# A change to a kernel

A Trainium2 kernel in Tile. Each change is traced through the code before it is run; then its result is given, and at the end why.

## The inputs

The reference program's inputs, by name, type and shape:

~~~text
x: float32 [16, 128, 512]
ctx_512: float32 [16, 128, 128]
L0_ffn_gate_weight: float32 [32, 512]
L0_ffn_e_bias: float32 [32]
L0_ffn_w1: float32 [32, 256, 512]
L0_ffn_w2: float32 [32, 512, 256]
L0_ffn_w3: float32 [32, 256, 512]
L0_ffn_shared_w1: float32 [256, 512]
L0_ffn_shared_w2: float32 [512, 256]
L0_ffn_shared_w3: float32 [256, 512]
~~~

## The kernel

This version passes the check below. Parts that the changes do not touch are left out, as marked.

~~~python
from contextlib import ExitStack, nullcontext
import concourse.bass as bass
import concourse.tile as tile
from concourse import mybir
from concourse.bass import ts
from concourse.masks import make_identity
from concourse._compat import with_exitstack
F32 = mybir.dt.float32
F16 = mybir.dt.float16
I32 = mybir.dt.int32
AF = mybir.ActivationFunctionType
ALU = mybir.AluOpType
AX = mybir.AxisListType
PSUM = bass.MemoryType.PSUM
DRAM = bass.MemoryType.DRAM
P = 128
EPS = 1e-5
HD = 16
G = 4
# ... lines 20 to 24 left out
NW = 3
ROOM = [704, 660, 640, 628, 616, 608, 604, 600, 596, 584, 580, 560, 544, 540, 540, 536]
ROOM += [528, 520, 512, 512, 508, 500, 496, 492, 488, 480, 480, 472, 464, 460, 448, 440]
CAPS = (
    [704, 672] + [640] * 3 + [608] * 6 + [576] + [544] * 6 + [512] * 7 + [480] * 5 + [448] * 2
)
ORDER = [18, 0, 11, 1, 29, 2, 3, 4]
ORDER += [r for k in range(6) for r in (5 + k, 12 + k)]
ORDER += [*range(19, 29), 30, 31]
# ... lines 34 to 37 left out
def tile_xattn_moe(
    ctx: ExitStack,
# ... lines 40 to 52 left out
):
    nc = tc.nc
    B, S, D = x.shape
    E, _, ND, I = w1.shape
    NI = I // P
    KV = D // HD // G
    NT = B
    NTB = NT // 4
    TB = 512
    GE = E // NG
    begins = [sum(CAPS[r] for r in ORDER[:k]) for k in range(E + 1)]
    begin_of = {r: begins[k] for k, r in enumerate(ORDER)}
    NS = begins[E] // P
    const = ctx.enter_context(tc.tile_pool(name="const", bufs=1))
    x_only = ctx.enter_context(ExitStack())
    xpool = x_only.enter_context(tc.tile_pool(name="xp", bufs=1, side="right"))
    xtp = ctx.enter_context(tc.tile_pool(name="xt", bufs=1))
    xnp = ctx.enter_context(tc.tile_pool(name="xnp", bufs=3))
# ... lines 71 to 78 stand in the diff
        nc.vector.bn_stats(st, xs[b])
        nc.vector.bn_aggr(mv[:, norm[b], :], st)
    def layernorm_rstd(first, n, eng=nc.vector):
        ve = xnp.tile([P, B], F32, tag="ve", name="ve")[:, 0:n]
        eng.tensor_scalar(ve, mv[:, first : first + n, 1], EPS, None, ALU.add)
        r = xnp.tile([P, B], I32, tag="r", name="r")[:, 0:n]
        eng.tensor_scalar(
            r, ve.bitcast(I32), -0.5, float(0x5F1FFFF9), ALU.mult, ALU.add
# ... lines 87 to 89 left out
        to = rstd[:, first : first + n]
        c1, c2 = 0.703952253, 0.703952253 * 2.38924456
        if eng is nc.vector:
            z = xnp.tile([P, B], F32, tag="z", name="z")[:, 0:n]
            eng.scalar_tensor_tensor(h, r, -c1, r, ALU.mult, ALU.mult)
# ... lines 95 to 99 left out
            eng.scalar_tensor_tensor(to, h, 1.875, r, ALU.add, ALU.mult)
        else:
# ... lines 102 to 104 left out
            eng.tensor_scalar(h, h, -c1, c2, ALU.mult, ALU.add)
# ... lines 106 to 111 left out
            eng.tensor_tensor(to, h, r, ALU.mult)
    def normalized(out, of, b, norm, eng=nc.vector):
        n = norm[b]
        eng.tensor_scalar(out, of, mv[:, n, 0:1], rstd[:, n : n + 1], ALU.subtract, ALU.mult)
    def normalized_T(b, dst, ps_tr):
        xn = xnp.tile([P, D], F32, tag="xn2", name="xn", bufs=4)
        normalized(xn, xs[b], b, FIRST)
        tr = ps_tr.tile([P, ND, P], F32, tag="tr", name="tr")
        for k in range(ND):
            nc.tensor.transpose(tr[:, k, :], xn[:, ts(k, P)], ident)
# ... lines 122 to 128 stand in the diff
    FIRST = [*range(12), *range(15, 18), 21]
    SECOND = [*range(12, 15), *range(18, 21), *range(22, 2 * B)]
    logits = const.tile([P, NT, E], F32, name="logits")
    gw = const.tile([P, ND, E], F32, name="gw")
    eb = const.tile([P, E], F32, name="eb")
    sup = const.tile([P, 2, ND, I], F32, name="sup")
    sdn = const.tile([P, NI, D], F32, name="sdn")
    rows = dram.tile([NT * P, D + E], F32, name="rows")
    not_small = const.tile([1, 1], I32, name="not_small")
    token = const.tile([P, NS], I32, name="token")
# ... lines 139 to 143 left out
    def iota(shape, pattern, mult, dtype, name, base=0):
        i = ints.tile(shape, I32, tag="i", name="i")
        nc.gpsimd.iota(i, pattern, base=base, channel_multiplier=mult)
        f = rc.tile(shape, dtype, name=name)
        nc.gpsimd.tensor_copy(f, i)
        return f
    def fixed(shape, dtype, name, value):
        t = rc.tile(shape, dtype, name=name)
# ... lines 152 to 160 left out
    in_order = ctx.enter_context(ExitStack())
    in_order.enter_context(tc.manual_schedule(engines=ORDERED))
# ... lines 163 to 167 left out
    ints = ctx.enter_context(tc.tile_pool(name="ints", bufs=2))
    slot_r = iota([P, P], [[1, P]], 0, F16, "slot_r")
    slice_q = iota([P, NS], [[1, NS]], 0, F16, "slice_q")
# ... lines 171 to 176 left out
    before = fixed([P, P], F16, "before", 0.0)
# ... lines 178 to 187 left out
    def gate_rows(b, eng):
        xn = xnp.tile([P, D], F32, tag="xn2", name="xn2", bufs=4)
        normalized(xn, xs[b], b, SECOND, eng)
        nc.sync.dma_start(rows[ts(b, P), 0:D], xn)
        xn2[b] = xn
    def gate_turn(b, tr, copy=nc.scalar.copy):
        xn = xn2.pop(b)
        for k in range(ND):
            nc.tensor.transpose(tr[:, k, :], xn[:, ts(k, P)], ident)
        copy(xnT[b // 4][:, :, ts(b % 4, P)], tr)
    def gate_logits(b, ps_lg):
        cols = ts(b % 4, P)
        lg = ps_lg.tile([P, 2 * P], F32, tag="lg", name="lg")[:, 0:E]
        for k in range(ND):
            nc.tensor.matmul(
                lg,
                lhsT=xnT[b // 4][:, k, cols],
                rhs=gw[:, k, :],
                start=(k == 0),
# ... lines 207 to 213 stand in the diff
        for w, acc in ((0, g), (1, u)):
            for d in range(ND):
                nc.tensor.matmul(
                    acc,
                    lhsT=sup[:, w, d, ts(i, P)],
                    rhs=xnT[k][:, d, :],
                    start=(d == 0),
                    stop=(d == ND - 1),
                )
                if d == ND - 1 and w == 0:
                    later.append(lambda: nc.scalar.activation(sl, g, AF.Silu))
                if d == ND - 1 and w == 1:
                    products.append(
                        lambda: nc.vector.tensor_tensor(acts[k][:, i, :], sl, u, ALU.mult)
                    )
                yield
    HP = 2 * HD
    NJ = KV // 2
    quarter = [slice(4 * k, 4 * k + 4) for k in range(NTB)]
    def attention_small():
        with ExitStack() as ph:
            kpool = ph.enter_context(tc.tile_pool(name="kp", bufs=1))
            ap2 = ph.enter_context(tc.tile_pool(name="ap2", bufs=2))
# ... lines 237 to 239 left out
            ps_lg = ph.enter_context(tc.tile_pool(name="ps_lg", bufs=1, space=PSUM))
# ... lines 241 to 252 left out
            for half, eng in enumerate((nc.sync, nc.scalar)):
                rows_of_half = slice(half * P // 2, (half + 1) * P // 2)
# ... lines 255 to 260 left out
            for k in range(1, NTB):
# ... lines 262 to 272 left out
            def keep_warm(n):
                for _ in range(n):
# ... lines 275 to 277 left out
            odd = kpool.tile([P, 2], F32, name="odd")
            for i in range(2):
                nc.vector.tensor_reduce(
                    odd[:, i : i + 1],
# ... lines 282 to 287 left out
            def keys(k, i):
                nc.scalar.activation(
                    kzs[k % 2][:, :, i, :], cTs[:, quarter[k], :], AF.Copy, scale=odd[:, i : i + 1]
# ... lines 291 to 294 left out
            def values_of(k):
                (nc.gpsimd.tensor_copy if k else nc.scalar.copy)(
# ... lines 297 to 299 left out
            kn = kpool.tile([P, NTB, 4 * KV], F32, name="kn")
# ... lines 301 to 313 left out
            def longest_turned():
                kTs.append(ps_lg.tile([P, 2 * P], F32, tag="lg", name="kT")[0:1, 0:P])
                nc.tensor.transpose(kTs[0], km, ident)
            def compare_lengths():
                kmax = kpool.tile([1, 1], F32, name="kmax")
                nc.vector.tensor_reduce(kmax, kTs[0], AX.X, ALU.max)
                nc.vector.tensor_scalar(
                    not_small, kmax, 75.0**2 * HD / D, None, ALU.is_ge
                )
            def rows_of(b):
# ... lines 324 to 333 left out
            rows_of(0)
# ... lines 335 to 337 left out
            H = P // 2
            halves = [slice(h * H, (h + 1) * H) for h in range(2)]
            def transposes(*sets, pool=ps_x, between=()):
                x = pool.tile(
                    [P, 2, 2, 2, P], F32, tag=("x" if pool is ps_x else "sc"), name="x"
                )
                for s, (of, split, _) in enumerate(sets):
                    for k in range(4):
                        for h, rows in enumerate(halves):
                            if split:
                                to = x[:, h, :, s, ts(k, P // 4)]
                                by = ident[rows, rows].rearrange("p (a b) -> p a b", a=2)
                            else:
                                to = x[:, h, k // 2, s, ts(k % 2, H)]
                                by = ident[rows, rows]
                            nc.tensor.matmul(
                                to,
                                lhsT=of[rows, k, :],
# ... lines 356 to 361 left out
                for s, (_, _, then) in enumerate(sets):
# ... lines 363 to 366 left out
            def queries(b):
                xn = xqs.pop(b).rearrange("p g k d -> p g (k d)")
                def then(x):
                    qTs[b] = ap2.tile([P, 2, 2, P], F32, tag="qT", name="qT")
                    (nc.scalar.copy if b > 1 else nc.vector.tensor_copy)(qTs[b], x)
                return xn, False, then
            def scores(b, i):
                scs = [ps_sc.tile([P, 2, TB], F32, tag="sc", name="sc") for _ in range(NJ // 2)]
                qT = qTs[b].rearrange("p h r s -> p (h r s)")
                for j in range(NJ):
                    rows = slice(j * HP, (j + 1) * HP)
# ... lines 378 to 385 left out
                for j, sc in enumerate(scs):
                    p = pp.tile([P, 2, TB], F32, tag="p", name="p")
                    nc.scalar.activation(p, sc, AF.Exp, scale=1.0 / HD**0.5)
                    ps[b, i, 2 * j], ps[b, i, 2 * j + 1] = p[:, 0], p[:, 1]
            def values(b, i):
                oT = ps_oT.tile([P, TB], F32, tag="oT", name="oT")
                for j in range(NJ):
                    nc.tensor.matmul(
                        oT[j * HP : (j + 1) * HP],
                        lhsT=vas[b // 4 % 2][:, b % 4, 2 * j + i, :],
                        rhs=ps.pop((b, i, j)),
# ... lines 397 to 406 left out
            def add(b, i, o, eng=nc.gpsimd):
                ri = ap2.tile([P, NJ, G], F32, tag="ri", name="ri")
                nc.vector.reciprocal(ri, o[:, :, :, HD])
                at = ap2.tile([P, NJ, G, HD], F32, tag="at", name="at")
                nc.vector.tensor_tensor(
                    at,
                    o[:, :, :, 0:HD],
                    ri.unsqueeze(3).to_broadcast([P, NJ, G, HD]),
                    ALU.mult,
                )
                part = xs[b].rearrange("p (j i g d) -> p i j g d", i=2, g=G, d=HD)[:, i]
                eng.tensor_tensor(part, part, at, ALU.add)
            def added(b, i, eng=nc.gpsimd):
                return (
                    oTs.pop((b, i)),
# ... lines 422 to 424 left out
            def turn_of(b, copy=nc.scalar.copy):
                def then(x):
                    copy(
                        xnT[b // 4][:, :, ts(b % 4, P)].rearrange(
# ... lines 429 to 432 left out
                return xn2.pop(b).rearrange("p (k d) -> p k d", d=P), False, then
# ... lines 434 to 439 left out
            def gate_parts(b):
                lgT = ps_lg.tile([P, 2 * P], F32, tag="lg", name="lgT")
                for k in range(ND):
                    nc.tensor.matmul(
                        lgT[k * E : (k + 1) * E],
                        lhsT=gw[:, k, :],
                        rhs=xnT[b // 4][:, k, ts(b % 4 // 2, 2 * P)],
# ... lines 447 to 451 left out
                nc.scalar.copy(parts_of[b], lgT)
            def gate_sums(b, copy=nc.vector.tensor_copy):
                t = parts_of.pop(b)
# ... lines 455 to 459 left out
                copy(logits[:, b : b + 2, :], lg.rearrange("p (b e) -> p b e", e=E))
            items = [(b, i) for b in range(B) for i in range(2)]
            N = len(items)
            head, middle, tail = {}, {}, {}
            def at(where, n, f, *a):
                where.setdefault(n, []).append((f, a))
            for b in (1, 2):
                at(head, 0, layernorm_stats, b, FIRST)
            at(tail, 0, layernorm_rstd, 1, 2)
            at(tail, 0, rows_of, 1)
            at(tail, 1, rows_of, 2)
            for b in (3, 4):
                at(tail, 1, layernorm_stats, b, FIRST)
            at(head, 2, layernorm_rstd, 3, 2, nc.gpsimd)
            at(tail, 2, layernorm_stats, 5, FIRST)
            for b, n in zip(range(6, B), (3, 4, 5, 7, 8, 9, 11, 13, 15, 17)):
                at(middle, n, layernorm_stats, b, FIRST)
            at(head, 5, layernorm_rstd, 5, 3, nc.gpsimd)
# ... lines 478 to 493 left out
            turned, parts, sums = {}, {}, {}
# ... lines 495 to 576 left out
    def attention_general():
        for b in range(B):
            nc.sync.dma_start(xs[b], x[b])
        with ExitStack() as ph:
            ps_tr = ph.enter_context(tc.tile_pool(name="ps_tr", bufs=1, space=PSUM))
            kpool = ph.enter_context(tc.tile_pool(name="kp", bufs=1))
            ap2 = ph.enter_context(tc.tile_pool(name="ap2", bufs=2))
# ... lines 584 to 643 left out
            HK = KV // 2
            def values(b, k):
# ... lines 646 to 657 left out
                if k % HK == HK - 1:
                    of = o.rearrange("p k g e -> p (k g) e")
                    ri = ap2.tile([P, HK * G], F32, tag="ri", name="ri")
                    nc.vector.reciprocal(ri, of[:, :, HD])
                    at = ap2.tile([P, HK * G, HD], F32, tag="at", name="at")
# ... lines 663 to 668 left out
                    half = xs[b][:, ts(k // HK, HK * G * HD)]
# ... lines 670 to 684 left out
        with ExitStack() as ph:
            ps_lg = ph.enter_context(tc.tile_pool(name="ps_lg", bufs=1, space=PSUM))
# ... lines 687 to 695 left out
    def all_weights(comb):
        with tc.tile_pool(name="rt", bufs=1) as rt:
            def new(shape, name):
                return rt.tile(shape, F32, tag=name, name=name)
            sg = new([P, NT, E], "sg")
# ... lines 701 to 705 left out
            NQ = NT * NG
            pair = sf.rearrange("p t (q a r) -> p (t q a) r", a=2, r=2)
            hi = new([P, NQ, 2], "hi")
            lo = new([P, NQ, 2], "lo")
# ... lines 710 to 717 left out
            s1 = new([P, NQ], "s1")
            nc.vector.tensor_tensor(s1, hi[:, :, 0], hi[:, :, 1], ALU.min)
            s2 = new([P, NQ], "s2")
# ... lines 721 to 763 left out
    def rest():
        with ExitStack() as ctx:
# ... lines 766 to 768 left out
            wp = ctx.enter_context(tc.tile_pool(name="wp", bufs=2))
# ... lines 770 to 780 left out
            with tc.tile_pool(name="ps_tr", bufs=2, space=PSUM) as ps_tr:
# ... lines 782 to 786 left out
            def expert_sum(up, dn, e=None):
                for k in range(NTB):
                    a = wp.tile([P, NI, TB], F32, tag="a", name="a")
                    for i in range(NI):
# ... lines 791 to 800 left out
                        sl = wp.tile([P, TB], F32, tag="sl", name="sl")
# ... lines 802 to 874 left out
    def experts(ups, in_order, later, products):
        ctx = ExitStack()
        early = ExitStack()
        flat = out.rearrange("b s d -> (b s) d")
        wp = ctx.enter_context(tc.tile_pool(name="wp", bufs=1))
        wup = [wp.tile([P, 2, ND, I], F32, name=f"wup{r}") for r in range(NW)]
        wdn = [wp.tile([P, NI, D], F32, name=f"wdn{r}") for r in range(NW)]
# ... lines 882 to 910 left out
        last = []
        def load_weights(k, up, down):
            r = k % NW
            with tc.issue_after(last[0]) if last else nullcontext():
                _, (e,) = nc.values_load_multi_w_load_instructions(
                    order[0:1, k : k + 1],
                    engines=[mybir.EngineType.SP],
                    min_val=0,
                    max_val=E - 1,
                    skip_runtime_bounds_check_because="experts' numbers",
                    bass_reorder=False,
                )
            both = [(wup[r][:, 0], w1), (wup[r][:, 1], w3)] if up else []
            if down:
                both.append((wdn[r], w2))
            for dst, src in both:
                dma = nc.sync.dma_start(
                    dst, src[bass.ds(e, 1)].rearrange("o p a b -> (o p) a b")
                )
            last[:] = [dma.ins]
        def bank():
            return ps_gu.tile([P, TB], F32, tag="gu", name="gu")
# ... lines 933 to 939 left out
        def route():
            rt = early.enter_context(tc.tile_pool(name="rt", bufs=1))
            def new(shape, name, dtype=F32, home=None):
                return rt.tile(shape, dtype, tag=home or name, name=name)
            sg = new([P, NT, E], "sg")
# ... lines 945 to 948 left out
            later.clear()
            product, product0, product1 = products
            products.clear()
            sf = new([P, NT, E], "sf")
            nc.vector.tensor_tensor(
                sf, sg, eb.unsqueeze(1).to_broadcast([P, NT, E]), ALU.add
            )
            NQ = NT * NG
            pair = sf.rearrange("p t (q a r) -> p (t q a) r", a=2, r=2)
            hi = new([P, NQ, 2], "hi")
            lo = new([P, NQ, 2], "lo")
            nc.vector.tensor_tensor(
                hi.rearrange("p q a -> p (q a)"), pair[:, :, 0], pair[:, :, 1], ALU.max
            )
            nc.vector.tensor_tensor(
                lo.rearrange("p q a -> p (q a)"), pair[:, :, 0], pair[:, :, 1], ALU.min
            )
            top = new([P, NQ], "top")
            nc.vector.tensor_tensor(top, hi[:, :, 0], hi[:, :, 1], ALU.max)
            s1 = new([P, NQ], "s1")
            nc.vector.tensor_tensor(s1, hi[:, :, 0], hi[:, :, 1], ALU.min)
            s2 = new([P, NQ], "s2")
            nc.vector.tensor_tensor(s2, lo[:, :, 0], lo[:, :, 1], ALU.max)
            nc.vector.tensor_tensor(s1, s1, s2, ALU.max)
            gs = new([P, NT, NG], "gs")
            nc.vector.tensor_tensor(gs.rearrange("p t q -> p (t q)"), top, s1, ALU.add)
# ... lines 975 to 985 left out
            product()
# ... lines 987 to 1025 left out
            nc.vector.tensor_tensor(comb, sel, sg, ALU.mult)
# ... lines 1027 to 1048 left out
            size = new([E, E], "size")
            nc.vector.scalar_tensor_tensor(
                size, count[0:E], float(E), expert[0:E], ALU.mult, ALU.subtract
            )
            less = new([E, E], "less", F16)
            nc.vector.tensor_scalar(less, size, size_p, None, ALU.is_lt)
# ... lines 1055 to 1096 left out
            nc.vector.tensor_scalar(
                more_than, size, size_p, None, ALU.is_gt, ALU.add, accum_out=place_e
# ... lines 1099 to 1106 left out
            nc.vector.tensor_scalar(limit, end_p, float(ROOM[0] - BIG), None, ALU.add)
# ... lines 1108 to 1115 left out
            nc.scalar.copy(logits, rank)
            nc.vector.tensor_copy(owner, owner_p)
            nc.vector.tensor_copy(order, owner[0:1, :])
            for k in range(NW):
                load_weights(k, True, True)
            up_matmuls(9)
            slots = new([P, NT, TOPK], "slots", home="hi")
            for b in range(NT):
                nc.vector.max(slots[:, b, :], key[:, b, :])
            si = new([P, NT, TOPK], "si", I32, home="lo")
# ... lines 1126 to 1129 left out
            sq = new([P, NT, TOPK], "sq", home="s1")
            nc.vector.tensor_copy(sq, qi)
            sr = new([P, NT, TOPK], "sr", F16, home="s2")
            nc.vector.tensor_copy(sr, si)
            def flags():
# ... lines 1135 to 1139 left out
                nc.vector.scalar_tensor_tensor(
                    more, most, float(ROOM[0]), not_small, ALU.is_gt, ALU.max
# ... lines 1142 to 1145 left out
            def weights():
# ... lines 1147 to 1154 left out
                nc.sync.dma_start(rows.rearrange("(t p) d -> p t d", p=P)[:, :, D:], comb)
            return sr, sq, weights, flags
        def shared_down(b):
            y = (ps_y, ps_z)[b % 2].tile([P, D], F32, tag="y", name="y")
            for i in range(NI):
                nc.tensor.matmul(
                    y,
                    lhsT=acts[b // 4][:, i, ts(b % 4, P)],
                    rhs=sdn[:, i, :],
                    start=(i == 0),
                    stop=(i == NI - 1),
                )
            products.append(lambda: add_down(b, y))
# ... lines 1168 to 1173 left out
        for b in range(NT):
            meanwhile = later + held
            held = list(products)
            if b > NT - NTB:
                meanwhile += held
                held.clear()
            later.clear()
            products.clear()
# ... lines 1182 to 1196 left out
            for _ in range(b % 2 if b < NT - NTB else (NT - b) // 2):
                shared_down(next(downs))
# ... lines 1199 to 1202 left out
        for b in downs:
            for f in products:
                f()
            products.clear()
            shared_down(b)
        for f in products:
            f()
        products.clear()
        early.close()
        ps_p = ctx.enter_context(tc.tile_pool(name="ps_p", bufs=6, space=PSUM))
        tp = ctx.enter_context(tc.tile_pool(name="tp", bufs=2))
# ... lines 1214 to 1229 stand in the diff
        def gather(j):
            t = xgs[:, j % NG_BUF, :]
            nc.gpsimd.indirect_dma_start(
                out=t,
                out_offset=None,
                in_=rows[:, :],
                in_offset=bass.IndirectOffsetOnAxis(ap=token[:, j : j + 1], axis=0),
                bounds_check=NT * P - 1,
# ... lines 1238 to 1240 left out
        H = P // 2
        NX = 4
        def turn(js):
            trs = [
                [ps_p.tile([P, 2, ND, H], F32, tag="p", name="trx") for _ in range(2)]
                for _ in range(-(-len(js) // 2))
            ]
            for s, j in enumerate(js):
                for d in range(ND):
                    for h in range(2):
                        rows_of_half = slice(h * H, (h + 1) * H)
                        nc.tensor.matmul(
                            trs[s // 2][h][:, s % 2, d, :],
                            lhsT=xg[j][rows_of_half, ts(d, P)],
                            rhs=ident[rows_of_half, rows_of_half],
                            start=True,
                            stop=True,
                            is_transpose=True,
                            tile_position=(h * H, 0),
                        )
            for s, j in enumerate(js):
                turned(j, [tr[:, s % 2] for tr in trs[s // 2]], nc.scalar.copy)
        def turned(j, tr, copy):
            for n, a, b, col in parts(j):
                for h in range(2):
# ... lines 1266 to 1303 stand in the diff
        def transpose(j):
            nc.vector.transpose(blocks[:, j % NB_BUF, :], xgs[:, j % NG_BUF, 0:D])
            weigh(j)
# ... lines 1307 to 1313 stand in the diff
                own, expert, by, t[:, D:], ALU.is_equal, ALU.mult, accum_out=wt[:, j : j + 1]
            )
            if ks[0] != ks[-1]:
                k = ks[0]
                nc.vector.tensor_tensor(
                    token2[:, k : k + 1], token[:, j : j + 1], outside[:, k : k + 1], ALU.add
                )
        jobs = {}
        now = 0
        def soon(f, after=1):
            jobs.setdefault(now + after, []).append(f)
# ... lines 1325 to 1336 stand in the diff
            if w == 0:
                sl = late.tile([P, 2, M], F32, tag="sg", name="sg", bufs=3)
                sl = banks[2] = sl.rearrange("p a b -> p (a b)")
                soon(lambda: nc.scalar.activation(sl[:, 0:m], acc[:, 0:m], AF.Silu))
            else:
# ... lines 1342 to 1348 stand in the diff
        sums = {}
        def weight_sums(k):
            a11, a12, a21, a22 = (
                wup[k % NW][:, :, d : d + 2, ts(i, P)] for i in range(2) for d in (0, 2)
            )
            s1, s2, s4 = (
                late.tile([P, 2, 2, P], F32, tag=name, name=name) for name in ("s1", "s2", "s4")
            )
            sums[k] = s1, s2, a21, s4
            return [
                lambda o=o, a=a, b=b, op=op: nc.vector.tensor_tensor(o, a, b, op)
                for o, a, b, op in (
                    (s1, a21, a22, ALU.add),
                    (s2, s1, a11, ALU.subtract),
                    (a21, a11, a21, ALU.subtract),
# ... lines 1364 to 1450 stand in the diff
                yield a, a + m
                a += m
        sent = {}
        def send(j, k, a, b):
            ins = nc.gpsimd.indirect_dma_start(
                out=flat,
                out_offset=bass.IndirectOffsetOnAxis(
# ... lines 1458 to 1464 left out
            ).ins
            for of in sent.setdefault(k, []):
                tc.declare_no_dep(ins, of, reason="tokens of one expert")
            for of in sent.get(k - 1, []):
                tc.add_manual_dep(ins, of.name, SYNC, reason="the place before")
            sent[k].append(ins)
        waiting = []
# ... lines 1472 to 1492 stand in the diff
            soon(lambda: evict(j, y))
        def evict(j, y):
            yws[j] = tp.tile([P, D], F32, tag="yw", name="yw", bufs=4)
            nc.scalar.activation(yws[j], y, AF.Copy, scale=wt[:, j : j + 1])
# ... lines 1497 to 1506 stand in the diff
        n_turned = n_gathered = n_down = 0
        def gather_next():
            nonlocal n_gathered
            while n_gathered < NS and (n_gathered < NG_BUF or n_gathered - NG_BUF in weighed):
                gather(n_gathered)
# ... lines 1512 to 1533 stand in the diff
            banks = {}
            for step in range(4):
                up(n, step // 2, step % 2, banks)
                yield
        def tick():
# ... lines 1539 to 1600 stand in the diff
                        break
                    if ready_downs and ready_downs[0][1] <= now:
                        down(ready_downs.pop(0)[0])
                    elif step + 1 < steps:
# ... lines 1605 to 1616 stand in the diff
            if ready_downs and ready_downs[0][1] <= now:
                down(ready_downs.pop(0)[0])
            now += 1
        for args in waiting:
            send(*args)
        in_order.close()
        ctx.close()
    pieces = [(k, i) for k in range(NTB) for i in range(NI)]
    left_over = attention_small()
    experts(pieces[1:], in_order, *left_over)
# ... lines 1627 to 1645 left out
):
# ... lines 1647 to 1649 left out
    def rows_inner(w):
        w = np.asarray(w)
        *lead, rows, k = w.shape
# ... lines 1653 to 1671 left out
    for name, a in ins.items():
        arrays[f"in_{name}_dram"] = a
        args.append(
            nc.dram_tensor(
                f"in_{name}_dram", a.shape, mybir.dt.from_np(a.dtype), kind="ExternalInput"
            ).ap()
        )
    args.append(
        nc.dram_tensor("out_0_dram", ins["x"].shape, F32, kind="ExternalOutput").ap()
# ... lines 1681 to 1685 left out
~~~

## The check

Each version is built for the chip and then run in the instruction-level simulator with its race detector on. The run must end, and the outputs must be finite and agree with the reference within bounds. A version can fail by a data race, a semaphore race, a deadlock, NaN or inf, wrong values, a read of memory that it has not written, or a refusal by the build. The simulator fills memory that was never written with NaN and refuses most reads of bytes that still belong to an earlier tile. Tile gives a tile its slot at its first write; tiles of one tag take their slots in the order in which the code first writes them, while other ready work may be reordered; a deadlock over slots is found when the kernel is built.

## Change 1, to the kernel above

~~~diff
--- before.py
+++ after.py
@@ -71,8 +71,10 @@
     dram = ctx.enter_context(tc.tile_pool(name="dram", bufs=1, space=DRAM))
     ident = const.tile([P, P], F32, name="ident")
     xs = [xpool.tile([P, D], F32, tag=f"x{b}", name=f"x{b}") for b in range(B)]
+    xall = xtp.tile([P, NTB * ND * TB], F32, name="xall")
     xnT = [
-        xtp.tile([P, ND, TB], F32, tag=f"xnT{k}", name=f"xnT{k}") for k in range(NTB)
+        xall[:, k * ND * TB : (k + 1) * ND * TB].rearrange("p (d t) -> p d t", d=ND)
+        for k in range(NTB)
     ]
     def layernorm_stats(b, norm):
         st = xnp.tile([P, 6], F32, tag="st", name="st")
@@ -122,7 +124,7 @@
         nc.scalar.copy(dst, tr)
         return xn
     rc = ctx.enter_context(tc.tile_pool(name="rc", bufs=1))
-    fp = ctx.enter_context(tc.tile_pool(name="fp", bufs=2))
+    fp = x_only.enter_context(tc.tile_pool(name="fp", bufs=2, side="right"))
     sap = ctx.enter_context(tc.tile_pool(name="sap", bufs=1))
     mv = const.tile([P, 2 * B, 2], F32, name="mv")
     rstd = const.tile([P, 2 * B], F32, name="rstd")
@@ -207,7 +209,23 @@
                 stop=(k == ND - 1),
             )
         nc.vector.tensor_copy(logits[:, b, :], lg)
-    acts = [sap.tile([P, NI, TB], F32, name=f"sa{k}") for k in range(NTB)]
+    HM = max(CAPS) // 2
+    HW = 3 * P
+    NH = 5
+    NA = 3
+    aall = sap.tile([P, NA * NI * 2 * HM], F32, name="sa")
+    acts = [
+        aall[:, k * NI * TB : (k + 1) * NI * TB].rearrange("p (i t) -> p i t", i=NI)
+        for k in range(NTB)
+    ]
+    acts_of = [
+        aall[:, r * NI * 2 * HM : (r + 1) * NI * 2 * HM].rearrange("p (i t) -> p i t", i=NI)
+        for r in range(NA)
+    ]
+    half = [
+        xall[:, r * ND * HW : (r + 1) * ND * HW].rearrange("p (d t) -> p d t", d=ND)
+        for r in range(NH)
+    ]
     def shared_up(k, i, bank, later, products):
         g, u = bank(), bank()
         sl = fp.tile([P, TB], F32, tag="ssl", name="ssl")
@@ -1214,16 +1232,22 @@
         pieces = []
         for k in range(E):
             first, end = begins[k], begins[k + 1]
-            if end - first > TB or k in (0, E - 1):
+            middle = first + ROOM[ORDER[k]] // 2
+            if k in (0, E - 1):
                 middle = (first + end + P) // 2 // P * P
-                pieces += [(k, first, middle), (k, middle, end)]
-            else:
-                pieces.append((k, first, end))
+            pieces += [(k, first, middle), (k, middle, end)]
         def parts(j):
             for n, (k, first, end) in enumerate(pieces):
                 a, b = max(first, j * P), min(end, (j + 1) * P)
                 if a < b:
                     yield n, a - j * P, b - j * P, a - first
+        def experts_at(j):
+            for k in range(E):
+                a, b = max(begins[k], j * P), min(begins[k + 1], (j + 1) * P)
+                if a < b:
+                    yield k, a - j * P, b - j * P, a - begins[k]
+        def slices_in(n):
+            return range(pieces[n][1] // P, -(-pieces[n][2] // P))
         xg, yws = {}, {}
         weighed = set()
         wt = wp.tile([P, NS], F32, name="wt")
@@ -1266,38 +1290,43 @@
                     a0, b0 = max(a, h * H), min(b, (h + 1) * H)
                     if a0 < b0:
                         copy(
-                            xnT[n % NTB][:, :, col + a0 - a : col + b0 - a],
+                            half[n % NH][:, :, col + a0 - a : col + b0 - a],
                             tr[h][:, :, a0 - h * H : b0 - h * H],
                         )
             weigh(j)
         Q = P // 4
-        def block_copies(js):
+        def block_copies(n):
             runs = []
             for q in range(4):
-                for j in js:
-                    for n, a, b, col in parts(j):
-                        if a <= q * Q < b:
-                            r, to = j % NB_BUF, col - a
-                            last = runs[-1] if runs else None
-                            if (
-                                last
-                                and last[0] == q
-                                and last[1] == n
-                                and last[2] + last[4] == r
-                                and last[3] + last[4] * P == to
-                            ):
-                                last[4] += 1
-                            else:
-                                runs.append([q, n, r, to, 1])
-            for q, n, r, to, many in runs:
+                for j in slices_in(n):
+                    if j < by_PE:
+                        continue
+                    a, b, col = next((a, b, c) for m, a, b, c in parts(j) if m == n)
+                    lo, hi = max(a, q * Q), min(b, (q + 1) * Q)
+                    if lo >= hi:
+                        continue
+                    r, to = j % NB_BUF, col + lo - a
+                    last = runs[-1] if runs and runs[-1][0] == q else None
+                    if (
+                        hi - lo == Q
+                        and last
+                        and last[4] == Q
+                        and last[1] + last[5] == r
+                        and last[3] + last[5] * P == to
+                    ):
+                        last[5] += 1
+                    else:
+                        runs.append([q, r, lo - q * Q, to, hi - lo, 1])
+            for q, r, lo, to, size, many in runs:
                 for c in range(4):
                     of = blocks[q * Q : (q + 1) * Q, r : r + many, :]
-                    of = of.rearrange("p s (k c j) -> p s k c j", c=4, j=Q)[:, :, :, c, :]
-                    dst = xnT[n % NTB][c * Q : (c + 1) * Q]
-                    at = min(max(to, 0), TB - many * P)
+                    of = of.rearrange("p s (k c j) -> p s k c j", c=4, j=Q)
+                    of = of[:, :, :, c, lo : lo + size]
+                    dst = half[n % NH][c * Q : (c + 1) * Q]
+                    at = max(0, min(to, HW - many * P))
                     dst = dst[:, :, at : at + many * P]
                     dst = dst.rearrange("p k (s t) -> p s k t", t=P)
-                    dst = dst[:, :, :, to + q * Q - at : to + (q + 1) * Q - at]
+                    dst = dst[:, :, :, to - at : to - at + size]
                     on_ACT = c != q or q % 2 == 0
                     copy = nc.scalar.copy if on_ACT else nc.vector.tensor_copy
                     yield on_ACT, 1 + many, lambda dst=dst, of=of, copy=copy: copy(dst, of)
@@ -1307,7 +1336,7 @@
         def weigh(j):
             t = xg.pop(j)
             weighed.add(j)
-            ks = [pieces[n][0] for n, *_ in parts(j)]
+            ks = [k for k, *_ in experts_at(j)]
             by = owner[:, ks[0] : ks[0] + 1] if ks[0] == ks[-1] else owner2[:, ks[0] : ks[0] + 1]
             own = tp.tile([P, E], F32, tag="own", name="own")
             nc.vector.scalar_tensor_tensor(
@@ -1325,12 +1354,13 @@
         def up(n, i, w, banks):
             k, first, end = pieces[n]
             m = min(end, begins[k] + ROOM[ORDER[k]]) - first
+            act = acts_of[k % NA][:, :, first - begins[k] : first - begins[k] + m]
             acc = banks[w] = ps_p.tile([P, TB], F32, tag="p", name="gu")
             for d in range(ND):
                 nc.tensor.matmul(
                     acc[:, 0:m],
                     lhsT=wup[k % NW][:, w, d, ts(i, P)],
-                    rhs=xnT[n % NTB][:, d, 0:m],
+                    rhs=half[n % NH][:, d, 0:m],
                     start=(d == 0),
                     stop=(d == ND - 1),
                 )
@@ -1342,7 +1372,7 @@
                 sl = banks[2]
                 soon(
                     lambda: nc.vector.tensor_tensor(
-                        acts[n % NTB][:, i, 0:m], sl[:, 0:m], acc[:, 0:m], ALU.mult
+                        act[:, i, :], sl[:, 0:m], acc[:, 0:m], ALU.mult
                     )
                 )
         M = TB // 2
@@ -1364,87 +1394,112 @@
                     (s4, a12, s2, ALU.subtract),
                 )
             ]
-        def width(n):
-            k, first, end = pieces[n]
-            return min(end, begins[k] + ROOM[ORDER[k]]) - first
-        def halves_of(n):
-            h = width(n) // 2
-            t = xnT[n % NTB]
-            return [t[:, d : d + 2, c * h : (c + 1) * h] for d in (0, 2) for c in range(2)]
+        def halves_of(k):
+            h = ROOM[ORDER[k]] // 2
+            return [
+                half[n % NH][:, d : d + 2, 0:h] for d in (0, 2) for n in (2 * k, 2 * k + 1)
+            ]
         tsums = {}
-        def token_sums(n):
-            h = width(n) // 2
-            b11, b12, b21, b22 = halves_of(n)
+        def token_sums(k):
+            b11, b12, b21, b22 = halves_of(k)
+            h = ROOM[ORDER[k]] // 2
             t1, t2, t4 = (
-                late.tile([P, 2, M], F32, tag=name, name=name)[:, :, 0:h]
+                late.tile([P, 2, HM], F32, tag=name, name=name)[:, :, 0:h]
                 for name in ("t1", "t2", "t4")
             )
-            tsums[n] = t1, t2, b12, t4
+            tsums[k] = t1, t2, b12, t4
             for out_, a, b in ((t1, b12, b11), (t2, b22, t1), (b12, b22, b12), (t4, b21, t2)):
                 yield lambda o=out_, a=a, b=b: nc.vector.tensor_tensor(o, a, b, ALU.subtract)
-        def product(acc, w, x, h, first=True):
-            for i in range(2):
+        def product(acc, w, x, first=True):
+            h = x.shape[-1]
+            outs = range(w.shape[1])
+            for i in outs:
                 for d in range(2):
                     nc.tensor.matmul(
                         acc[:, i, 0:h],
                         lhsT=w[:, i, d, :],
                         rhs=x[:, d, :],
                         start=(first and i == d == 0),
-                        stop=(i == d == 1),
+                        stop=(i == outs[-1] and d == 1),
                         skip_group_check=not first,
                     )
-        def seven(n):
-            k = pieces[n][0]
-            h = width(n) // 2
+        def add(out_, a, b):
+            soon(lambda: nc.vector.tensor_tensor(out_, a, b, ALU.add))
+        def seven(k):
+            h = ROOM[ORDER[k]] // 2
+            act = acts_of[k % NA]
             a11, a12, _, a22 = (
                 wup[k % NW][:, :, d : d + 2, ts(i, P)] for i in range(2) for d in (0, 2)
             )
             s1, s2, s3, s4 = sums[k]
-            b11, _, b21, b22 = halves_of(n)
-            t1, t2, t3, t4 = tsums.pop(n)
-            def bank():
-                return ps_p.tile([P, 2, M], F32, tag="p", name="p")
-            def kept(name, bufs=2):
-                return late.tile([P, 2, M], F32, tag=name, name=name, bufs=bufs)[:, :, 0:h]
-            def add(out_, a, b):
-                soon(lambda: nc.vector.tensor_tensor(out_, a, b, ALU.add))
-            def gated(of, to, after):
-                sl = late.tile([P, 2, M], F32, tag="sg", name="sg", bufs=3)
-                if len(of.shape) == 4:
-                    sl, g, u = sl[:, :, 0:h], of[:, :, 0], of[:, :, 1]
+            b11, _, b21, b22 = halves_of(k)
+            t1, t2, t3, t4 = tsums.pop(k)
+            both = 2 * h <= TB
+            size = M if both else HM
+            def new(name, n, size, bufs=2):
+                t = late.tile([P, 4 * M if name == "z" else TB], F32, tag=name, name=name, bufs=bufs)
+                return t[:, 0 : n * size].rearrange("p (n t) -> p n t", n=n)[:, :, 0:h]
+            def silu(to, of, after):
+                soon(lambda: nc.scalar.activation(to, of, AF.Silu), after)
+            def times(to, a, b, after):
+                soon(lambda: nc.vector.tensor_tensor(to, a, b, ALU.mult), after)
+            act0, act1 = act[:, 0, 0:h], act[:, 1, 0:h]
+            act2 = act[:, :, h : 2 * h]
+            for w in (slice(0, 2),) if both else (slice(0, 1), slice(1, 2)):
+                many = w.stop - w.start
+                def bank():
+                    p = ps_p.tile([P, TB], F32, tag="p", name="p")
+                    return p[:, 0 : many * size].rearrange("p (n t) -> p n t", n=many)[:, :, 0:h]
+                pa, p1 = bank(), new("p1", many, size, 1)
+                product(pa, a11[:, w], b11)
+                soon(lambda p1=p1, pa=pa: nc.scalar.copy(p1, pa))
+                yield
+                pb, u2 = bank(), new("u2", many, size)
+                product(pb, s2[:, w], t2)
+                add(u2, p1, pb)
+                yield
+                pc = bank()
+                z = new("z", 2 * many, size)
+                z0, z1 = z[:, 0:many], z[:, many : 2 * many]
+                product(pc, s1[:, w], t1)
+                add(z1, u2, pc)
+                yield
+                pd = bank()
+                product(pd, s3[:, w], t3)
+                add(z1, z1, pd)
+                yield
+                product(pa, a12[:, w], b21, first=False)
+                if both:
+                    sl = new("sg", 1, TB, 3)[:, 0]
+                    silu(sl, pa[:, 0], 1)
+                    times(act0, sl, pa[:, 1], 2)
+                elif w.start == 0:
+                    silu(act0, pa[:, 0], 1)
                 else:
-                    sl, g, u = sl[:, 0, 0:h], of[:, 0], of[:, 1]
-                soon(lambda: nc.scalar.activation(sl, g, AF.Silu), after)
-                soon(lambda: nc.vector.tensor_tensor(to, sl, u, ALU.mult), after + 1)
-            act = acts[n % NTB]
-            pa, p1 = bank(), kept("p1", 1)
-            product(pa, a11, b11, h)
-            soon(lambda: nc.scalar.copy(p1, pa[:, :, 0:h]))
-            yield
-            pb, u2 = bank(), kept("u2")
-            product(pb, s2, t2, h)
-            add(u2, p1, pb[:, :, 0:h])
-            yield
-            pc = bank()
-            z = late.tile([P, 2, 2, M], F32, tag="z", name="z")[:, :, :, 0:h]
-            product(pc, s1, t1, h)
-            add(z[:, 1], u2, pc[:, :, 0:h])
-            yield
-            pd = bank()
-            product(pd, s3, t3, h)
-            add(z[:, 1], z[:, 1], pd[:, :, 0:h])
-            yield
-            product(pa, a12, b21, h, first=False)
-            gated(pa[:, :, 0:h], act[:, 0, 0:h], 1)
-            yield
-            product(pc, s4, b22, h, first=False)
-            add(z[:, 0], u2, pc[:, :, 0:h])
-            gated(z, act[:, :, h : 2 * h], 2)
-            yield
-            product(pd, a22, t4, h, first=False)
-            add(u2, u2, pd[:, :, 0:h])
-            gated(u2, act[:, 1, 0:h], 2)
-            yield
+                    times(act0, act0, pa[:, 0], 1)
+                yield
+                product(pc, s4[:, w], b22, first=False)
+                add(z0, u2, pc)
+                if both:
+                    sl = new("sg", 2, M, 3)
+                    silu(sl, z[:, 0::2], 2)
+                    times(act2, sl, z[:, 1::2], 3)
+                elif w.start == 0:
+                    silu(act2, z, 2)
+                else:
+                    times(act2, act2, z, 2)
+                yield
+                product(pd, a22[:, w], t4, first=False)
+                add(u2, u2, pd)
+                if both:
+                    sl = new("sg", 1, TB, 3)[:, 0]
+                    silu(sl, u2[:, 0], 2)
+                    times(act1, sl, u2[:, 1], 3)
+                elif w.start == 0:
+                    silu(act1, u2[:, 0], 2)
+                else:
+                    times(act1, act1, u2[:, 0], 2)
+                yield
         def columns(a, b):
             m = next(m for m in (P, P // 2, P // 4) if a % m == b % m == 0)
             while a < b:
@@ -1472,21 +1527,21 @@
         def down(j):
             y = (ps_y, ps_z)[j % 2].tile([P, D], F32, tag="y", name="y")
             groups = [
-                (n, c0, c1, col + c0 - a)
-                for n, a, b, col in parts(j)
+                (k, c0, c1, col + c0 - a)
+                for k, a, b, col in experts_at(j)
                 for c0, c1 in columns(a, b)
             ]
             for i in range(NI):
-                for n, c0, c1, col in groups:
+                for k, c0, c1, col in groups:
                     nc.tensor.matmul(
                         y[c0:c1, :],
-                        lhsT=acts[n % NTB][:, i, col : col + c1 - c0],
-                        rhs=wdn[pieces[n][0] % NW][:, i, :],
+                        lhsT=acts_of[k % NA][:, i, col : col + c1 - c0],
+                        rhs=wdn[k % NW][:, i, :],
                         start=(i == 0),
                         stop=(i == NI - 1),
                         **({} if c1 - c0 == P else dict(tile_position=(0, c0))),
                     )
-            ks = sorted({pieces[n][0] for n, *_ in parts(j)})
+            ks = [k for k, *_ in experts_at(j)]
             if len(ks) > 1 or (j + 1) * P == begins[ks[0] + 1]:
                 if ks[0] + NW < E:
                     load_weights(ks[0] + NW, False, True)
@@ -1497,10 +1552,7 @@
             for args in waiting:
                 send(*args)
             waiting.clear()
-            rows_of = {}
-            for n, a, b, _ in parts(j):
-                k = pieces[n][0]
-                rows_of[k] = (rows_of.get(k, (a,))[0], b)
+            rows_of = {k: (a, b) for k, a, b, _ in experts_at(j)}
             ks = sorted(rows_of)
             send(j, ks[0], *rows_of[ks[0]])
             waiting.extend((j, k, *rows_of[k]) for k in ks[1:])
@@ -1512,22 +1564,22 @@
                 n_gathered += 1
         def turn_next(n):
             nonlocal n_turned
-            js = range(n_turned, min(n_turned + n, NS))
+            js = range(n_turned, min(n_turned + n, by_PE))
             gather_next()
             turn(js)
             n_turned += len(js)
-        def slices_of(n):
-            end = pieces[n][2]
-            return -(-end // P), end // P
-        turn_next(slices_of(0)[0])
+        def last_slice(n):
+            return -(-pieces[n][2] // P)
+        NB_BUF = 9
+        by_PE = last_slice(3)
+        blocks = tp.tile([P, NB_BUF, D], F32, name="blocks", bufs=1)
+        turn_next(last_slice(0))
         shared_down(last_down)
         for f in products:
             f()
         x_only.close()
         late = ctx.enter_context(tc.tile_pool(name="late", bufs=2, side="right"))
-        NB_BUF = 10
-        KEPT = 1
-        blocks = late.tile([P, NB_BUF, D], F32, name="blocks", bufs=1)
+        KEPT = 2
         def fast(k):
             return 0 < k < E - 1
         def direct(n):
@@ -1539,62 +1591,73 @@
             nonlocal now
             for f in jobs.pop(now, []):
                 f()
-        n_copied = n_turned
         ready_downs = []
+        last_piece = len(pieces) - 1
+        n_copied = 4
         for n in range(len(pieces)):
             k = pieces[n][0]
-            steps = 7 if fast(k) else 4
-            ending = n + 1 == len(pieces) or pieces[n + 1][0] > k
-            last_piece = len(pieces) - 1
-            if n:
-                lag = 3 if fast(pieces[n - 1][0]) else 0
-                whole = slices_of(n - 1)[1]
-                ready_downs += [(j, now + lag) for j in range(n_down, whole)]
-                n_down = whole
-            many = max(len(ready_downs) - KEPT, 0) if n < last_piece - 1 else 0
-            planned = [(2 * i + 1) * steps // (2 * many) for i in range(many)]
-            by_PE = range(0)
-            if n == 0:
-                by_PE = range(n_turned, slices_of(1)[0])
-                n_copied = n_turned = slices_of(1)[0]
+            odd = n % 2
+            if not odd:
+                of_k = None
+            if fast(k):
+                if not odd:
+                    of_k = seven(k)
+                steps = 7 if ROOM[ORDER[k]] > TB else 3 if odd else 4
+            else:
+                of_k = direct(n)
+                steps = 4
             on_DVE, on_ACT = [], []
-            if ending and fast(k + 1):
+            if not odd and fast(k + 1):
                 on_DVE += [(4, f) for f in weight_sums(k + 1)]
-            if n < last_piece and fast(pieces[n + 1][0]):
-                on_DVE += [(3, f) for f in token_sums(n + 1)]
-            turning = [
-                (5, lambda j=j: transpose(j))
-                for j in range(n_turned, slices_of(min(n + 3, last_piece))[0])
-            ]
-            n_turned = max(n_turned, slices_of(min(n + 3, last_piece))[0])
-            to_copy = range(n_copied, slices_of(min(n + 2, last_piece))[0])
-            n_copied = to_copy.stop
-            assert n_turned - to_copy.start <= NB_BUF
-            copying = list(block_copies(to_copy))
-            if n == 0:
-                on_DVE += turning[: len(to_copy)]
-                del turning[: len(to_copy)]
+            to_turn = last_slice(min(n + 4, last_piece)) if n else 0
+            turning = [(5, lambda j=j: transpose(j)) for j in range(n_turned, to_turn)]
+            n_turned = max(n_turned, to_turn)
+            copying = []
+            while n_copied <= min(n + 3, last_piece):
+                copying += block_copies(n_copied)
+                n_copied += 1
+            if n == 1:
+                first = last_slice(4) - by_PE
+                on_DVE += turning[:first]
+                del turning[:first]
             on_ACT += [(c, f) for a, c, f in copying if a]
             on_DVE += [(c, f) for a, c, f in copying if not a]
+            if odd and fast(k + 1):
+                on_DVE += [(4, f) for f in token_sums(k + 1)]
             on_DVE += turning
+            new_downs = []
+            if not odd and k:
+                lag = 3 if fast(k - 1) else 0
+                whole = begins[k] // P
+                new_downs = [(j, now + lag) for j in range(n_down, whole)]
+                n_down = whole
+            if k == E - 1 and odd:
+                whole = pieces[n][1] // P
+                new_downs = [(j, now) for j in range(n_down, whole)]
+                n_down = whole
+            ready_downs += new_downs
+            many = max(len(ready_downs) - KEPT, 0)
+            many = many if odd else -(-many // 2)
+            planned = [(2 * i + 1) * steps // (2 * many) for i in range(many)]
             dues = [1.0 + 1.5 * planned.count(step) for step in range(steps)]
             done = 0.0
             sides = [(side, sum(c for c, _ in side)) for side in (on_DVE, on_ACT)]
             lefts = [total for _, total in sides]
-            for step, _ in enumerate(seven(n) if fast(k) else direct(n)):
+            for step in range(steps):
+                next(of_k)
                 tick()
                 done += dues[step]
-                if step == 1 and by_PE:
-                    turn(by_PE)
+                if n < 2 and n_turned < by_PE:
+                    turn_next(2)
                 for i, (side, total) in enumerate(sides):
                     due = done / sum(dues)
-                    if n == 0:
+                    if n == 1:
                         due = max(0.0, 2 * due - 1) if i else min(1.0, 2 * due)
                     while side and lefts[i] > total * (1 - due) + 0.01:
                         c, f = side.pop(0)
                         f()
                         lefts[i] -= c
-                if n >= last_piece - 1:
+                if k == E - 1:
                     planned += [step] * 2
                 for _ in range(planned.count(step)):
                     if n == last_piece and len(ready_downs) == 1:
@@ -1605,12 +1668,11 @@
                         planned.append(step + 1)
                 gather_next()
                 now += 1
-            for side, _ in sides:
-                for _, f in side:
-                    f()
-                side.clear()
-            if ending and k + NW < E:
-                load_weights(k + NW, True, False)
+            assert not on_DVE and not on_ACT
+            if odd:
+                assert next(of_k, None) is None
+                if k + NW < E:
+                    load_weights(k + NW, True, False)
         ready_downs += [(j, 0) for j in range(n_down, NS)]
         while jobs or ready_downs:
             tick()
~~~

### Trace

1. The hunks in order.
 - `xall` [128, 8192] replaces four xnT tiles, with xnT as views.
 - `fp` moves into `x_only`, right side.
 - `aall` [128, 4224] holds `acts` (4 x 1024) and `acts_of` (3 x 1408); `half` is 5 views of 1536 on xall.
 - `pieces` now has two per expert, split at ROOM/2 but for the last expert; `experts_at` and `slices_in` are new.
 - `turned` and `block_copies` write `half[n % NH]`.
 - `weigh` uses `experts_at`; `up` reads half and writes acts_of.
 - `halves_of`, `token_sums`, `product` and `seven` go per expert, with one pass or two.
 - `down` is per expert; `blocks` moves to `tp` with 9 slots; the loop plans turns, copies and downs anew.

2. View bounds. half ends at 5*4*384 = 7680 of 8192. acts ends at 4*2*512 = 4096 and acts_of at 3*2*704 = 4224. The widest piece is 352 (704/2), or 672-330 = 342 for the next expert, under HW = 384. Both fit.

3. Does `down` read bytes of aall nobody wrote? Shared products write 0..4095. Only slot 2, i=1 passes that: it starts at 2816+704 = 3520, so columns from 576 up are unwritten at first. Its first user is k=2 (ORDER 11, CAPS 576, ROOM 560): columns 560..575 are never produced by the expert but end at element 4095, which `acts[3]` wrote. The next user is k=5 (CAPS 640, ROOM 640), which writes all 640. Later users of the slot need at most 608. Slot 0 at k=3 reads 660..671, left by the shared acts. Every byte read is written and finite.

4. Slots of half. Iteration n copies piece n+3 into slot (n-2)%5. Even n: piece n-2 belongs to the expert whose `seven` ended in n-1. Odd n: the live pieces are n-1, n (running), n+1, n+2 (token sums) and n+3, five distinct slots. `token_sums(k + 1)` at odd n reads pieces n+1 and n+2, copied in n-2 and n-1. Closed.

5. First trips. pieces: (0,0,256), (0,256,512), (1,512,864), (1,864,1216), (2,1216,1496), (2,1496,1792). by_PE = ceil(1216/128) = 10. Slices 0 and 1 are turned before the loop; n=0 turns two in each of four steps, reaching 10, so pieces 0..3 are ready. Slice 9 also puts its 64 columns of piece 4 into half[4], and `if j < by_PE: continue` skips them later. At n=1, last_slice(5) = 14 gives slices 10..13, the first two ahead on DVE. ACT copies of piece 4 start only once due exceeds one half, by when the whole DVE list is issued. The transposes precede their readers.

6. Ring of blocks. In iteration n the oldest slice still wanted is the first of piece n+3 and the newest is the last of n+4. Two pieces span at most 352+342 columns, so at most 7 slices, under 9. An ACT copy issued after a newer DVE transpose therefore cannot find its block overwritten.

7. block_copies indices. After 32x32 transposes, partition q*32+f with free (k,c,t) is token q*32+t, feature 128k+32c+f. The source slice `lo : lo + size` picks tokens; the destination partitions c*32+f are right. The last column to+(many-1)*128+size is at most 384, so with at = 384-many*128 the offset plus size is at most 128. Merging needs size 32 on both sides, so lo is 0. Partition starts are 0/32/64/96. Legal.

8. `seven`. h <= 256: one pass of 7 yields, driven 4+3. Otherwise two passes, 14 yields, driven 7+7; both loops test 512, so the closing assertion holds. Bank: 2*256 or 352 columns, within 512. z: 4*256 = 1024 or 2*352 = 704 of 1024. z index is half*many+w, so `0::2` is gate and `1::2` up, matching act[:, i, h:2h]. In two passes, SiLU goes into act first and `times` multiplies it by the up result later. The lambdas bind p1 and pa; the helpers bind by argument.

9. PSUM flags. The first product has start only at i=d=0, clearing the bank's bits; i=1 then overwrites clear bits, as the Trainium skill's PSUM page states. The second product adds where bits are set. Four accumulators live among six buffers. Each `times` or `add` has at most one PSUM input.

10. s1/s2/s4 and t1/t2/t4 have two buffers: expert k and k+1 only. weight_sums(k+1) runs in k's even iteration, with wup[k+1] loaded at the end of k-2. b12 is rewritten only after t1 read it, in DVE list order. wup[k] reloads after k's last product is issued.

11. acts_of reuse. Expert k overwrites k-3. Its downs became ready in k-2, and at most two are kept past k-2's odd half; the FIFO list drains them in k-1. The lag: the last `times` is at T+3, the ready time at T+4, with `tick()` before the downs. For k-1 = 0, the job is at T+1 and the down follows that tick. At n=63, whole = 17408//128 = 136; slices 134 and 135 need only piece 62, finished by the first tick.

12. Do downs pile up on ps_y/ps_z? At most 2+5 are ready; even plans 3, odd 2. Over four steps the plan is 0,2,3, and the first two are the kept, ready ones. For the last expert two or more per step occur; evictions on ACT depend only on earlier work. No cycle.

13. down columns: CAPS are multiples of 32, so groups stay aligned; act columns h..2h continue 0..h, so one lhsT slice spans both halves. Last expert: 192+248 = 440 = ROOM.

14. Space. late: 64 KiB falls to 48.5 (blocks leaves, t grows by 4.5). Left side: +18 blocks, -4 fp, +0.5 sa = +14.5. The late phase is 1 KiB smaller. Before x_only closes, the right holds 32+4 = 36 KiB, less than late's 48.5. The attention and routing phase grows by only 512 bytes; its total cannot be formed from the printed lines.

15. fp lifetime: `ssl` is used by shared_up, whose products run before `x_only.close()`. `late` then reuses those bytes under Tile's release order. NG_BUF's value is not printed; gather_next runs each step and turns are about two per iteration on average, so it stays ahead for any moderate ring.

16. Weighing. No fault is found. The riskiest new access is down's read past ROOM in slot 2 at k=2, closed by `acts` covering element 4095 exactly; next is the five-slot rotation, closed by `while n_copied <= min(n + 3, last_piece)`. A small risk remains in the extra 512 bytes and in unseen lines. The forecast is a pass.

Verdict before the run: it passes the check (chance of passing: 85 in 100).

### Result

The version passed the check.

## Why change 1 passed

A near version read memory that it had not written, or went out of bounds:

~~~text
RuntimeError: Attempt to read data for sbuf tensor blocks_2931 (id: 464) accessed memory that's potentially conflicting with
  - hq_2843 (line 865, id: 457)
  - hr_2868 (line 864, id: 459)
~~~

From that version to this one:

~~~diff
--- before.py
+++ after.py
@@ -1617,4 +1617,8 @@
                 copying += block_copies(n_copied)
                 n_copied += 1
+            if n == 1:
+                first = last_slice(4) - by_PE
+                on_DVE += turning[:first]
+                del turning[:first]
             on_ACT += [(c, f) for a, c, f in copying if a]
             on_DVE += [(c, f) for a, c, f in copying if not a]
@@ -1648,4 +1652,6 @@
                 for i, (side, total) in enumerate(sides):
                     due = done / sum(dues)
+                    if n == 1:
+                        due = max(0.0, 2 * due - 1) if i else min(1.0, 2 * due)
                     while side and lefts[i] > total * (1 - due) + 0.01:
                         c, f = side.pop(0)
~~~

The start-up of the `blocks` ring is where this could most easily have broken. Iteration n copies piece n+3 and transposes slices up to `last_slice(min(n + 4, last_piece))`, so a copy normally reads blocks transposed one iteration earlier. But `to_turn` is 0 at n=0. At n=1 `block_copies(4)` therefore needs slices 10 and 11 (`by_PE` is 10, `last_slice(4)` is 12) in the same iteration that transposes them.

`on_DVE += turning[:first]`, with first = 2, puts those two ahead of every VectorE copy. The `due` lines finish the VectorE list at one half and start the ACT list only past it, and the VectorE side is served first in each step.

The near version lacks exactly these lines. Its copies stood before the transposes on VectorE, and ACT copies could be issued from the first step. A copy in code ahead of its writer has nothing to wait for. The message says so: a read of `blocks_2931` hit bytes conflicting with `hq_2843` and `hr_2868`. The reader was likely one of the piece 4 copies; the message does not name it. The rule, that most reads of bytes that still belong to an earlier tile are refused, comes from the stated check, and the message shows it for this read. What a chip would return was not run.

The trace in hindsight. Step 5 decided it, with the right slices and the right issue order, though step 16 ranked other accesses as riskier.

Step 6, "Two pieces span at most 352+342 columns": pieces 2 and 3 span 704. Both are turned by PE; the widest pair in the ring is 330+342 = 672, so seven slices still bound it.

Step 11, "Its downs became ready in k-2": the slice shared by k-3 and k-2 becomes ready in k-1. It heads at least three new ones and only two are kept, so it is issued before k.

Step 11, slices 134 and 135 "need only piece 62": slice 134 also holds 64 columns of expert 30.

Steps 14 and 15 rested on left-out totals and `NG_BUF`; the pass settles the space and the gather order for this version.

To carry over. When a software pipeline transposes one stage ahead of its copies, run the first iterations by hand: where the lead is missing, check that each block's transpose is issued before its first copy on every engine's list.
